# A change to a kernel

A Trainium2 kernel in Tile. Each change is traced through the code before it is run; then its result is given, and at the end why.

## The inputs

From the reference program:

~~~python
kernel_name = 'mk_cond_resid_d1_seqx_r2_26c2ff'
_drawn_inputs = setup_inputs
def setup_inputs(seed: int=0):
    np.random.seed(seed)
    _w = jnp.asarray
    def _rec_inputs():
        import jax
        import jax.numpy as jnp
        _rk = jax.random.key(seed)
        x = -0.000125 + 0.9999 * jax.random.normal(jax.random.fold_in(_rk, 1), (32, 512, 512), jnp.float32)
        _lenS = 512 - jax.random.randint(jax.random.fold_in(_rk, 7), (32,), 0, max(1, 512 // 4) + 1, jnp.int32)
        _lenS2 = 512 - jax.random.randint(jax.random.fold_in(_rk, 8), (32,), 0, max(1, 512 // 4) + 1, jnp.int32)
        cond_1024 = -0.00493535 + 1.00056 * jax.random.normal(jax.random.fold_in(_rk, 11), (32, 512), jnp.float32)
        return (x, cond_1024)
    x, cond_1024 = _rec_inputs()
    def _L0_cond_setup():
        import jax, jax.numpy as jnp
        import numpy as np
        import math
        N, T, D, H = (64, 256, 512, 512)
        def lstm_forward(x, h0, Wx, Wh, b):
            Hd = h0.shape[1]
            xW = jnp.einsum('ntd,dg->ntg', x, Wx) + b
            c0 = jnp.zeros_like(h0)
            def step(carry, xw_t):
                prev_h, prev_c = carry
                a = xw_t + prev_h @ Wh
                i = jax.nn.sigmoid(a[:, :Hd])
                f = jax.nn.sigmoid(a[:, Hd:2 * Hd])
                o = jax.nn.sigmoid(a[:, 2 * Hd:3 * Hd])
                g = jnp.tanh(a[:, 3 * Hd:])
                next_c = f * prev_c + i * g
                next_h = o * jnp.tanh(next_c)
                return ((next_h, next_c), next_h)
            (_, _), hs = jax.lax.scan(step, (h0, c0), jnp.swapaxes(xW, 0, 1))
            return jnp.swapaxes(hs, 0, 1)
        key = jax.random.key(seed)
        k1, k2, k3, k4 = jax.random.split(key, 4)
        x = jax.random.normal(k1, (N, T, D), dtype=jnp.float32)
        h0 = jax.random.normal(k2, (N, H), dtype=jnp.float32)
        Wx = jax.random.normal(k3, (D, 4 * H), dtype=jnp.float32) / math.sqrt(D)
        Wh = jax.random.normal(k4, (H, 4 * H), dtype=jnp.float32) / math.sqrt(H)
        b = jnp.zeros((4 * H,), dtype=jnp.float32)
        return {'x': x, 'h0': h0, 'Wx': Wx, 'Wh': Wh, 'b': b}
    _L0_cond_all = _L0_cond_setup()
    _L0_cond_in = {k: v for k, v in _L0_cond_all.items() if k in ('Wx', 'Wh', 'b')}
    del _L0_cond_all
    return {'x': x, 'cond_1024': cond_1024, 'L0_cond_Wx': _L0_cond_in['Wx'], 'L0_cond_Wh': _L0_cond_in['Wh'], 'L0_cond_b': _L0_cond_in['b']}
def setup_inputs(seed=0):
    import zlib
    import numpy as np
    out = dict(_drawn_inputs(seed))
    spreads = {'L0_cond_b': (0.0, 0.1)}
    factors = {}
    for name, (base, spread) in spreads.items():
        noise = np.random.default_rng([zlib.crc32(name.encode()), seed]).standard_normal(out[name].shape)
        drawn = base * np.exp(spread * noise) if base else spread * noise
        out[name] = jnp.asarray(drawn.astype(out[name].dtype))
    for name, factor in factors.items():
        out[name] = (out[name] * factor).astype(out[name].dtype)
    return out
~~~

## The kernel

This version passes the check below. Parts that the changes do not touch are left out, as marked.

~~~python
from bisect import insort
from contextlib import ExitStack
from itertools import count as count_from
import concourse.bass as bass
import concourse.tile as tile
from concourse import mybir
from concourse._compat import with_exitstack
F32 = mybir.dt.float32
AF = mybir.ActivationFunctionType
PSUM = bass.MemoryType.PSUM
DRAM = bass.MemoryType.DRAM
P = 128
B = 32
T = 512
NJ = 4
G = 4
IFG = 3 * P
ROW = 8
NROWS = T // ROW
C = 256
MO = 4
A_OPS = [('add', 2, 3), ('add', 1, 8), ('add', 0, 9), ('add', 6, 7), ('sub', 11, 0), ('sub', 6, 4), ('sub', 13, 2), ('sub', 12, 1), ('add', 1, 3), ('add', 13, 16), ('add', 5, 8), ('add', 3, 5), ('add', 4, 18), ('sub', 6, 0), ('sub', 4, 11), ('add', 5, 22), ('add', 19, 21), ('sub', 7, 19)]
A_OF = [0, 8, 0, 1, 9, 10, 11, 1, 12, 14, 15, 17, 16, 5, 13, 18, 2, 19, 20, 4, 21, 22, 23, 24, 25, 7]
B_OF = [[(2, 1), (3, 1)], [(6, 1)], [(3, 1), (0, -1)], [(4, 1), (6, 1)], [(0, 1), (6, 1)], [(0, 1)], [(1, 1), (3, 1)], [(4, 1), (7, -1)], [(1, 1), (3, 1), (4, 1), (6, 1), (5, -1), (7, -1)], [(3, 1), (0, -1)], [(4, 1), (6, 1), (5, -1), (7, -1)], [(0, 1), (7, -1)], [(4, 1), (0, -1)], [(5, 1)], [(3, 1), (7, -1)], [(1, 1), (6, 1), (2, -1)], [(2, 1), (6, -1)], [(1, 1), (6, 1), (2, -1), (5, -1)], [(2, 1), (1, -1)], [(1, 1)], [(0, 1), (2, 1), (5, 1), (7, 1), (1, -1), (3, -1), (4, -1), (6, -1)], [(1, 1), (3, 1), (7, -1)], [(7, 1)], [(1, 1), (4, 1), (6, 1), (2, -1), (5, -1), (7, -1)], [(4, 1), (7, -1)], [(5, 1), (7, 1), (1, -1), (3, -1)]]
C_OPS = [('sub', 4, 1), ('sub', 26, 3), ('sub', 26, 5), ('sub', 2, 28), ('sub', 3, 28), ('sub', 0, 29), ('sub', 29, 7), ('sub', 6, 32), ('add', 3, 32), ('sub', 33, 8), ('add', 8, 0), ('sub', 9, 27), ('add', 35, 10), ('sub', 11, 7), ('add', 37, 39), ('add', 27, 12), ('add', 39, 12), ('sub', 14, 40), ('sub', 13, 15), ('sub', 1, 15), ('sub', 16, 44), ('add', 1, 16), ('sub', 46, 17), ('sub', 45, 18), ('add', 13, 19), ('sub', 19, 49), ('sub', 20, 2), ('sub', 52, 42), ('sub', 21, 19), ('add', 6, 54), ('add', 14, 55), ('add', 14, 54), ('add', 53, 22), ('add', 55, 22), ('sub', 23, 17), ('add', 56, 60), ('add', 58, 61), ('add', 24, 61), ('add', 52, 63), ('sub', 63, 36), ('sub', 25, 57), ('sub', 25, 65)]
C_OF = [30, 38, 31, 34, 41, 48, 47, 43, 62, 50, 51, 59, 64, 66, 67, 56]
R = len(A_OF)
PAIR_A_OPS = [('add', 0, 1), ('add', 2, 3), ('add', 0, 3), ('sub', 1, 3), ('sub', 2, 0), ('sub', 5, 0), ('sub', 1, 9)]
PAIR_A_OF = [4, 5, 0, 1, 0, 3, 6, 7, 8, 8, 9, 3, 5, 10]
PAIR_B = [22, 5, 19, 13, 14, 12, 11, 24, 2, 16, 26, 17, 18, 1]
PAIR_C_OPS = [('add', 2, 3), ('add', 0, 4), ('add', 1, 4), ('add', 1, 5), ('add', 0, 5), ('add', 18, 6), ('sub', 16, 6), ('add', 19, 7), ('add', 20, 8), ('add', 2, 10), ('add', 23, 9), ('sub', 24, 11), ('add', 23, 12), ('add', 24, 12), ('add', 26, 13)]
PAIR_C_OF = [21, 14, 28, 15, 17, 25, 27, 22]
B_OF.append([(1, 1), (6, 1), (2, -1)])
PER = ROW * MO
HEAD = 6 * ROW
TAIL = 2 * ROW
NSB = (T - HEAD - TAIL) // PER
END = HEAD + NSB * PER
assert END + TAIL == T
LEAD = 25
NODES = 10
FIXED = 160
ROOM = 4300
FIRST_SUMS = 1200
BETWEEN = 1300
HEAD_ROOM = 5000
FILL_ROOM = 3000
HALF_ROOM = 2000
SPACING = 5
LATE_ORDER = (1, 0, 2, 3, (0, (0, 1)), (0, (2, 3)))
COPIED = (23, 24, 25)
SLACK = [2, 2, 2, 8]
PAIR_SLACK = [2, 6]
AHEAD = 5
RAW_FIRST = 4
def rows_by_use():
    found = []
    def visit(v):
        if v < 2 * MO:
            found.append(v // 2)
        else:
            visit(A_OPS[v - 2 * MO][1])
            visit(A_OPS[v - 2 * MO][2])
    for v in A_OF:
        visit(v)
    return list(dict.fromkeys(found))
ROWS_AT = rows_by_use()
PAIR_ROW = 2
UNITS = (
    [(0, 0), (1, 0)]
    + [(0, j) for j in range(1, NJ)]
    + [(1, j) for j in range(1, NJ)]
    + [(i, j) for i in range(2, PAIR_ROW) for j in range(NJ)]
)
EARLY = 2
RESIDENT = (0, 1, 5)
B_AT = [B_OF.index(b) for b in B_OF]
B_OPS = [
# ... lines 79 to 111 left out
    -26,
    (3, "add", 4, 6),
    -4,
    (4, "add", 0, 6),
    -5,
    (0, "add", 2, 3),
    -1,
]
def check_sums():
    value = {b: {b: 1} for b in range(8)}
    for op in B_OPS:
        if isinstance(op, int):
            continue
        n, how, a, b = op
        total = dict(value[a])
        for block, sign in value[b].items():
            total[block] = total.get(block, 0) + (sign if how == "add" else -sign)
        value[8 + n] = {block: sign for block, sign in total.items() if sign}
    for n, terms in enumerate(B_OF):
        assert len(terms) == 1 or value[8 + B_AT[n]] == dict(terms)
check_sums()
PAIR_AT = len(UNITS)
PAIRS = len(PAIR_A_OF)
SECOND_AT = PAIR_AT + PAIRS
OFF = 16
START_STEP = HEAD - LEAD
START = START_STEP + OFF
UNIT_AT = list(range(len(UNITS)))
def second_begin(n):
    return n + n * (START - SECOND_AT - PAIRS) // PAIRS
def begin(n):
    half, at = divmod(n, R // 2)
    return PER // 2 * half + at + (at >= 5) + (at >= 9)
def streamed(n):
    return len(B_OF[n]) > 1 or B_OF[n][0][0] not in RESIDENT
LAST = START + PER * (NSB - 1) + begin(R - 1)
HALVES = LAST + 3 - OFF
LOAD_AT = (2, 14, 15)
EARLY_SUMS = (
    (12, 2, 5, None, "sub", 4, 0),
    (16, 4, 6, 0, "sub", 2, 6),
    (7, 5, 6.5, 2, "sub", 4, 7),
    (2, 5, 7, 3, "sub", 3, 0),
    (15, 6, 7.5, 1, "sub", 1, 8),
    (17, 7, 8.5, 3, "sub", 9, 5),
    (18, 7, 9, 2, "sub", 2, 1),
    (14, 8, 9.5, None, "sub", 3, 7),
    (11, 8, 10, None, "sub", 0, 7),
)
LATE_SUMS = (
    (0, 16, 18, "add", 2, 3, True),
    (4, 19, 20, "add", 0, 6, True),
    (3, 22, 23, "add", 4, 6, True),
    (10, 25, 26, "sub", 8, 5, False),
    (10, 25, 27, "sub", 8, 7, True),
    (8, 29, 30, "add", 8, 1, False),
    (8, 29, 31, "add", 8, 3, True),
    (6, 33, 34, "add", 1, 3, True),
    (21, 36, 37, "sub", 8, 7, True),
    (25, 39, 40, "sub", 5, 8, True),
    (23, 44, 45, "sub", 8, 2, False),
    (23, 44, 46, "add", 8, 1, True),
    (20, 48, 49, "sub", 0, 8, False),
    (20, 48, 50, "sub", 8, 3, True),
)
RELOADS = ((42, 10),)
SINGLES = ((23, 22, 7), (24, 1, 6))
RELEASES = ((26, 4), (27, 6), (40, 7), (51, 2), (51, 3))
ROWS_IN = (0, 1, 2, 10)
DIRECT = (14, 12, 11)
EARLY_SINGLES = (1, 22)
XW_AT = 11
LATE_ROW = END // ROW
LATE_END = END + ROW + 4
LATE_AT = [LAST + 2 + SPACING * u for u in range(NJ + 2)]
LATE_PLAN = (
    ((1, 0), (1, 1), (5, 0)),
    ((5, 1), (6, 0), (6, 1)),
    ((7, 0), (7, 1)),
    ((2, 0), (2, 1), (3, 0)),
    ((3, 1), (4, 0), (4, 1)),
)
FILL_FROM, FILL_TO = LAST + 4, T - 3 + OFF
class Scheme:
    def __init__(self, mo, a_ops, a_of, b_of, c_ops, c_of, begin, late5, copied, slack):
        self.mo, self.a_ops, self.a_of, self.b_of, self.c_ops, self.c_of = mo, a_ops, a_of, b_of, c_ops, c_of
        self.begin, self.late5 = begin, late5
        r = self.r = len(a_of)
        self.node_uses = [a_of.count(v) for v in range(2 * mo + len(a_ops))]
        for _, a, b in a_ops:
            self.node_uses[a] += 1
            self.node_uses[b] += 1
        ready = list(range(r))
        for _, a, b in c_ops:
            ready.append(max(ready[a], ready[b]))
        self.by_ready = {n: [r + i for i in range(len(c_ops)) if ready[r + i] == n] for n in range(r)}
        uses = self.uses = [0] * len(ready)
        self.copied = set()
        for i, (_, a, b) in enumerate(c_ops):
            n = ready[r + i]
            uses[a] += 1
            uses[b] += 1
            for v, other in ((a, b), (b, a)):
                if v < r and (v != n or other == v or n in copied):
                    self.copied.add(v)
        for v in c_of:
            uses[v] += 1
            if v < r:
                self.copied.add(v)
        users = {v: [r + i for i, (_, a, b) in enumerate(c_ops) if v in (a, b)] for v in range(len(ready))}
        at_half = self.at_half = set()
        for v in range(len(ready) - 1, r - 1, -1):
            n = ready[v]
            if (n in c_ops[v - r][1:] and n not in copied) or any(ready[u] == n and u in at_half for u in users[v]):
                at_half.add(v)
        def done_at(n):
            return begin(n) + 4
        limit = self.limit = {}
        for v in range(len(ready) - 1, r - 1, -1):
            n = ready[v]
            limit[v] = min(
                [limit[u] if u not in at_half else done_at(ready[u]) for u in users[v]]
                + [done_at(n) + 1 + slack[at // NJ] for at, u in enumerate(c_of) if u == v]
            )
            if v not in at_half and limit[v] < done_at(n) + 2:
                at_half.add(v)
class Run:
    def __init__(self, scheme, at, row):
        self.scheme, self.at, self.row = scheme, at, row
CYCLE = Scheme(
    MO, A_OPS, A_OF, list(range(R)), C_OPS, C_OF, begin, lambda n: n % (R // 2) in (4, 8, 12), COPIED, SLACK
)
FIRST_PAIR, SECOND_PAIR = (
    Scheme(2, PAIR_A_OPS, PAIR_A_OF, PAIR_B, PAIR_C_OPS, PAIR_C_OF, begin, lambda n: False, (), slack)
    for begin, slack in ((lambda n: n, [2, 2]), (second_begin, PAIR_SLACK))
)
RUNS = [Run(FIRST_PAIR, PAIR_AT, PAIR_ROW), Run(SECOND_PAIR, SECOND_AT, PAIR_ROW + 2)] + [
    Run(CYCLE, START + PER * sb, HEAD // ROW + MO * sb) for sb in range(NSB)
]
AT_FIRST = ((4, (4,)), (3, (2, 3)), (2, (7,)), (0, (1,)), (1, (6,)), (0, (5,)))
IN_STEPS = ((4, (4,)), (2, (7,)), (0, (1,)), (1, (6,)), (0, (5,)), (1, (5,)), (3, (2, 3)))
# ... lines 253 to 264 left out
):
    nc = tc.nc
    const = ctx.enter_context(tc.tile_pool(name="const", bufs=1))
    xpool = ctx.enter_context(tc.tile_pool(name="xpool", bufs=7))
    spool = ctx.enter_context(tc.tile_pool(name="spool", bufs=4))
    rpool = ctx.enter_context(tc.tile_pool(name="rpool", bufs=1))
    upool = ctx.enter_context(tc.tile_pool(name="upool", bufs=1))
    opool = ctx.enter_context(tc.tile_pool(name="opool", bufs=2))
    work = ctx.enter_context(tc.tile_pool(name="work", bufs=1))
    dram = ctx.enter_context(tc.tile_pool(name="dram", bufs=1, space=DRAM))
    psum = ctx.enter_context(tc.tile_pool(name="psum", bufs=1, space=PSUM))
    gates = [psum.tile([P, G * P], F32, name=f"gates_{i}") for i in range(2)]
    accs = [psum.tile([P, 2, C], F32, name=f"acc_{i}") for i in range(2)]
    p5 = psum.tile([P, 2, C], F32, name="p5")
    pps = [psum.tile([P, 2, C], F32, name=f"pp_{i}") for i in range(3)]
    bias_t = const.tile([P, G * NJ], F32, name="bias_t")
    bias_sb = const.tile([P, G * P], F32, name="bias_sb")
    h_init = const.tile([P, NJ, B], F32, name="h_init")
    wh_sb = const.tile([P, NJ, NJ, 2 * C], F32, name="wh_sb")
    raw_sb = const.tile([P, 8, 4, C], F32, name="raw_sb")
    raw = [raw_sb[:, i] for i in range(8)]
    tt_sb = const.tile([P, 8, 4, C], F32, name="tt_sb")
    tt_ = [tt_sb[:, i] for i in range(8)]
    rows, xw, stored = {}, {}, {}
    def load_row(i, a=0, b=ROW, queue=nc.sync):
        if i not in rows:
            rows[i] = xpool.tile([P, ROW, NJ, B], F32, name=f"row_{i}", tag="row")
        queue.dma_start(
            out=rows[i][:, a:b].rearrange("p t q b -> p (t q b)"),
            in_=x[i][:, a * P : b * P],
        )
    xr = {}
    def load_residual(t):
        m = xr[t] = xr[t + 1] = opool.tile([P, 2, NJ, B], F32, name=f"xr_{t}", tag="xr")
        i, a = divmod(t, ROW)
        nc.sync.dma_start(
            out=m.rearrange("p t q b -> p (t q b)"),
            in_=x[i][:, a * P : (a + 2) * P],
        )
    load_row(0, 0, 4, nc.scalar)
    load_row(0, 4, 8, nc.scalar)
    c_init = work.tile([P, P], F32, name="c_init", tag="c", bufs=2)
# ... lines 307 to 321 left out
    def t_pair(j):
        w, t = raw_sb[:, j::NJ], tt_sb[:, j::NJ]
        return [
            lambda: nc.vector.tensor_sub(t[:, :, 0::3], w[:, :, 1::2], w[:, :, 0:2]),
            lambda: nc.vector.tensor_sub(t[:, :, 1], w[:, :, 3], t[:, :, 0]),
            lambda: nc.vector.tensor_sub(t[:, :, 2], w[:, :, 2], t[:, :, 1]),
        ]
    def t_sums(i):
        w, t = raw[i], tt_[i]
        return [
            lambda: nc.vector.tensor_sub(t[:, 0::3], w[:, 1::2], w[:, 0:2]),
            lambda: nc.vector.tensor_sub(t[:, 1], w[:, 3], t[:, 0]),
            lambda: nc.vector.tensor_sub(t[:, 2], w[:, 2], t[:, 1]),
        ]
    def raw_factor(i, s):
        return raw[i][:, {1: 0, 2: 2, 3: 3}[s]] if s in (1, 2, 3) else tt_[i][:, {4: 2, 5: 0, 6: 1, 7: 3}[s]]
    PLACE = {1: (0, 0), 5: (0, 1), 6: (0, 2), 4: (1, 0), 7: (1, 1), 2: (1, 2), 3: (1, 3)}
    kept = {
        n: (
            dram.tile([P, 3 * C], F32, name=f"keep_a_{n}"),
            dram.tile([P, 4 * C], F32, name=f"keep_b_{n}"),
        )
        for n in range(len(B_OF))
        if streamed(n) and B_AT[n] == n
    }
    def keep(n, parts):
        a, b = kept[n]
        if len(parts) == 2:
            nc.sync.dma_start(out=a, in_=parts[0].rearrange("p n c -> p (n c)"))
            nc.sync.dma_start(out=b, in_=parts[1].rearrange("p n c -> p (n c)"))
            return
        a, b = (t.rearrange("p (n c) -> p n c", c=C) for t in kept[n])
        for to, part in zip((a[:, 0:1], a[:, 1:3], b[:, 0:2], b[:, 2:4]), parts):
            nc.sync.dma_start(out=to, in_=part)
    def parts_of(i):
        return raw[i][:, 0:1], tt_[i][:, 0:2], tt_[i][:, 2:4], raw[i][:, 2:4]
    def ring(n, name):
        return (
            rpool.tile([P, 3, C], F32, name=f"wa_{name}", tag="wa", bufs=3),
            rpool.tile([P, 4, C], F32, name=f"wb_{name}", tag="wb", bufs=4),
        )
    def views(t):
        a, b = t
        return (a[:, 0:1], a[:, 1:3]) + ((b[:, 0:2], b[:, 2:4]) if b is not None else ())
    def sources(u):
        return parts_of(u) if isinstance(u, int) else u if len(u) == 4 else views(u)
    def combine(engine, to, how, a, b, parts):
        for part in parts:
            fn = engine.tensor_add if how == "add" else engine.tensor_sub
            fn(sources(to)[part], sources(a)[part], sources(b)[part])
    state = {}
    A_PART, B_PART, WHOLE = (0, 1), (2, 3), (0, 1, 2, 3)
    scratch = []
    def scratch_tile(i):
        return xpool.tile([P, ROW, NJ, B], F32, name=f"scratch_{i}", tag="row").rearrange("p t q b -> p (t q b)")
    def scratch_set(a, b):
        return a.rearrange("p (n c) -> p n c", c=C)[:, 0:3], b.rearrange("p (n c) -> p n c", c=C)
    late, stored_sums = [], set()
    def keep_now(n, t):
        keep(n, sources(t) if isinstance(t, int) else t)
        stored_sums.update((n, half) for half in range(2))
    def make(n, at, by, to, how, a, b, keeps=True):
        done = []
        def part(k):
            t = to()
            combine(nc.vector, t, how, a() if callable(a) else a, b() if callable(b) else b, (k,))
            done.append(k)
            if keeps and len(t) == 4:
                dst = kept[n][k // 2].rearrange("p (n c) -> p n c", c=C)
                nc.sync.dma_start(out=dst[:, ((0, 1), (1, 3), (0, 2), (2, 4))[k][0] : ((0, 1), (1, 3), (0, 2), (2, 4))[k][1]], in_=t[k])
            elif keeps and k % 2:
                nc.sync.dma_start(out=kept[n][k // 2], in_=t[k // 2].rearrange("p n c -> p (n c)"))
            if keeps and k % 2:
                stored_sums.add((n, k // 2))
        for k in range(4):
            push(
                by + k / 8,
                (1 if k == 0 else 2) * C,
                lambda k=k: part(k),
                lambda _, k=k: state["window"] >= at and len(done) == k,
            )
    def in_ring(n):
        job = jobs[PAIR_AT + PAIR_B.index(n)]
        def to():
            if not hasattr(job, "ring"):
                job.ring = ring(None, f"make_{n}")
            return job.ring
        return to
    S = [lambda i=i: scratch[i] for i in range(5)]
    def reload(n, t):
        for to, k in zip(t, kept[n]):
            nc.sync.dma_start(out=to.rearrange("p n c -> p (n c)"), in_=k)
    def head(v):
        state["window"] = v
        if v == 2:
            tiles = []
            for i in range(2):
                k = PAIR_ROW + 1 + i
                rows[k] = xpool.tile([P, ROW, NJ, B], F32, name=f"row_{k}", tag="row")
                tiles.append(scratch_tile(i))
            unit_free.append(rows[PAIR_ROW + 2].rearrange("p (h t) q b -> p h (t q b)", h=2))
            scratch.extend(ring(None, name) for name in ("early_0", "early_1"))
            in_ring(12)()
            extra.append(tiles[0].rearrange("p (h c) -> p h c", h=2))
            scratch.append(scratch_set(tiles[1], tiles[0]))
            spread = [upool.tile([P, 2, C], F32, name=f"early_{i}", tag="xw", bufs=4) for i in range(4)]
            scratch.append((spread[0][:, 0:1], *spread[1:]))
            late.append(tiles[1])
            for args in EARLY_SUMS:
                n, at, by, to, how, a, b = args
                make(n, at, by, S[to] if isinstance(to, int) else in_ring(n), how, *(u if u < 8 else S[u - 8] for u in (a, b)))
        if v == PAIR_AT + 4:
            pair_free.extend(
                spool.tile([P, 2, 2 * C], F32, name=f"slot_h{i}", tag="sums", bufs=2) for i in range(2)
            )
        if v == PAIR_AT + 5:
            pair_free.extend(t for t in unit_free if any(t is u for u in spare + pair_slots))
            pair_free.append(extra[0])
        if v == OFF:
            scratch.append(scratch_set(late[0], scratch_tile(2)))
            for n, at, by, how, a, b, keeps in LATE_SUMS:
                make(n, at, by, S[4], how, *(u if u < 8 else S[4] for u in (a, b)), keeps)
        for at, n in RELOADS:
            if v == at:
                reload(n, scratch[4])
        for at, n, i in SINGLES:
            if v == at:
                keep_now(n, i)
        for at, i in RELEASES:
            if v == at:
                free.extend(as_slot(t[i]) for t in (raw, tt_))
        if v == SECOND_AT + 8:
            assert len(pair_free) == 6
            pair_free[:] = [t for t in pair_free if t is not extra[0]]
            for t in pair_free:
                if any(t is u for u in pair_slots):
                    node_free.extend(pair[:, e] for pair, u in zip(node_pairs[3:], pair_slots) if u is t for e in range(2))
                else:
                    free.append(t)
            pair_free.clear()
    def inner_sums(a, s):
        v = nc.vector
        return [s[:, g] for g in range(4)], [
            lambda: v.tensor_add(s[:, 0], a(1, 0), a(1, 1)),
            lambda: v.tensor_sub(s[:, 1], s[:, 0], a(0, 0)),
            lambda: v.tensor_sub(s[:, 2], a(0, 0), a(1, 0)),
            lambda: v.tensor_sub(s[:, 3], a(0, 1), s[:, 1]),
        ]
    def block(src):
        return lambda g, e: src[:, 4 * g : 4 * g + 4, e]
    def raw_block(i, k):
        return rows[i][:, :, 2 * k : 2 * k + 2]
    due, order = [], count_from(0)
    def push(window, columns, fn, ready):
        insort(due, (window, next(order), columns, fn, ready))
    def run_due(v, room):
        i = spent = 0
        while i < len(due):
            window, _, columns, fn, ready = due[i]
            if window > v and (columns + FIXED > room - spent or not ready(v)):
                i += 1
                continue
            assert ready(window)
            due.pop(i)
            fn()
            spent += columns + FIXED
            i = 0
        return spent
    nodes, node_uses = {}, {}
    node_pairs = [const.tile([P, 2, ROW, 2, B], F32, name=f"nodes_{i}") for i in range(NODES // 2)]
    node_free = [pair[:, e] for pair in node_pairs[:3] for e in range(2)]
    def node(sb, v):
        if v < 2 * sb.scheme.mo:
            return raw_block(sb.row + v // 2, v % 2)
        return nodes[sb, v]
    def node_done(sb, v):
        if v < 2 * sb.scheme.mo:
            return
        node_uses[sb, v] -= 1
        if node_uses[sb, v] == 0:
            node_free.append(nodes.pop((sb, v)))
    def push_sums(job, sb, n):
        mo, a_ops, a_of = sb.scheme.mo, sb.scheme.a_ops, sb.scheme.a_of
        def want(v):
# ... lines 506 to 511 left out
            def make():
                dst = nodes[sb, v] = node_free.pop(0)
                fn = nc.vector.tensor_add if how == "add" else nc.vector.tensor_sub
                fn(dst, node(sb, a), node(sb, b))
                node_done(sb, a)
                node_done(sb, b)
            push(
                job.w,
                4 * P,
                make,
                lambda _: len(node_free) > 0 and all(u < 2 * mo or (sb, u) in nodes for u in (a, b)),
            )
        want(a_of[n])
        s = job.sums = [None] * 4
        def push_sum(i, fn):
            def go():
                s[i] = spool.tile([P, 4, B], F32, name=f"s{i}_{sb.at}_{n}", tag=f"s{i}", bufs=(4, 6, 4, 4)[i])
                fn(nc.vector, block(node(sb, a_of[n])))
            push(
                job.w + i,
                P,
                go,
                lambda v: v + 1 >= job.w + i
                and (a_of[n] < 2 * mo or (sb, a_of[n]) in nodes)
                and (i % 2 == 0 or s[i // 2] is not None),
            )
        push_sum(0, lambda v, a: v.tensor_add(s[0], a(1, 0), a(1, 1)))
# ... lines 539 to 541 left out
    def left(a, s, sums):
        if s in (1, 2, 4):
            return a(*{1: (0, 0), 2: (0, 1), 4: (1, 1)}[s])
        return sums[{5: 0, 6: 1, 7: 2, 3: 3}[s]]
    jobs = {}
    count = 0
    def new_job(w, late5=False):
        nonlocal count
        job = Job()
        job.w, job.w5 = w, w + late5
        job.acc = accs[w % 2][:, w // 2 % 2]
        job.pp = pps[2 * count % 3], pps[(2 * count + 1) % 3]
        count += 1
        jobs[w] = job
        return job
    def product(job, s, part=None):
        early = job.w < EARLY
        first = gates[job.w].rearrange("p (n c) -> p n c", c=C) if early else job.pp[0]
# ... lines 560 to 568 left out
        for m, (a, w) in enumerate(job.factors(s)):
            if part not in (None, m):
                continue
            for t in range(4):
# ... lines 573 to 580 left out
    def products(v):
        for late, ss in AT_FIRST if v < OFF else IN_STEPS:
            job = jobs.get(v - late)
            for s in ss if job and job.w < LATE_AT[0] else ():
                if job.w < EARLY and s not in (4, 7):
# ... lines 586 to 588 left out
                if s == 4:
                    job.release()
        for late, parts in enumerate(LATE_PLAN):
            job = jobs.get(v - late)
            for s, part in parts if job and job.w >= LATE_AT[0] else ():
                product(job, s, part)
# ... lines 595 to 608 left out
    def evacuate_at_first(v):
        finish_halves(v)
        second_sum(v)
        third_sum(v)
        job = jobs.get(v - 1)
        if job and job.w >= EARLY:
            copy_first(job)
            copy_fifth(job)
    def finish_halves(v):
        taken = 0
        for half, late in ((1, 5), (0, 4)):
            job = jobs.get(v - late)
            if job:
                taken += job.finish(half)
        return taken
    def second_sum(v):
        job = jobs.get(v - 2)
        if not job or job.w < EARLY:
            return 0
        nc.vector.tensor_add(job.pu[:, 1], job.acc, job.p5)
        return C + FIXED
    def third_sum(v):
        job = jobs.get(v - 3)
        if not job:
            return 0
        if job.w >= EARLY:
            nc.scalar.copy(job.pp[0], job.pu)
        nc.scalar.copy(job.pp[1][:, 0], job.acc)
        nc.vector.tensor_add(job.pp[1][:, 1], job.acc, job.p5)
        return C + FIXED
    def copy_first(job):
        job.pu = upool.tile([P, 2, C], F32, name=f"pu_{job.w}", tag="pu", bufs=4)
        nc.scalar.copy(job.pu[:, 0], job.acc)
    def copy_fifth(job):
        job.p5 = upool.tile([P, C], F32, name=f"p5_{job.w}", tag="p5", bufs=4)
        nc.scalar.copy(job.p5, p5[:, job.w if job.w < EARLY else 0])
    spare = [const.tile([P, 2, 2 * C], F32, name="slot")]
# ... lines 646 to 651 left out
    def as_slot(t):
        return t.rearrange("p (h n) c -> p h (n c)", h=2)
    def store(i, j, f):
        if i not in stored:
            stored[i] = dram.tile([ROW, P, 2 * C], F32, name=f"xw_{i}", tag="xw", bufs=8)
        to = stored[i].rearrange("(g t) p c -> t p g c", g=2)
        for t in range(4):
            nc.sync.dma_start(out=to[t, j * B : (j + 1) * B], in_=f[t * B : (t + 1) * B])
    def store_half(i, h, js, f):
        if i not in stored:
            stored[i] = dram.tile([ROW, P, 2 * C], F32, name=f"xw_{i}", tag="xw", bufs=8)
        to = stored[i].rearrange("(u g t) p c -> u t p g c", u=2, g=2)
        for at, j in enumerate(js):
            for t in range(2):
                lo = (2 * at + t) * B
                nc.sync.dma_start(out=to[h, t, j * B : (j + 1) * B], in_=f[lo : lo + B])
    def half_block(src, h):
        return lambda g, e: src[:, 4 * h + 2 * g : 4 * h + 2 * g + 2, e]
    def half_factors(i, h, js, made):
        return lambda s: [
            (left(half_block(raw_block(i, k), h), s, made[k]), [raw_factor(NJ * k + j, s) for j in js])
            for k in range(2)
        ]
    def finish_unit(job, i, j, pool=unit_free):
        def finish(half):
# ... lines 677 to 683 left out
            if half:
                if isinstance(j, tuple):
                    store_half(i, *j, job.f)
                else:
                    store(i, j, job.f)
                pool.append(job.f)
            return 0
        return finish
    sums, left_uses, moved = {}, {}, set()
    def last_use(sb, v):
        c = sb.scheme
        return [u for u in (c.c_ops[v - c.r][1:] if v >= c.r else ()) if left_uses.get((sb, u)) == 1 and u not in c.c_of]
    def slot(sb, v):
        ends = last_use(sb, v)
        if ends:
            sums[sb, v] = sums[sb, ends[0]]
            moved.add((sb, ends[0]))
        else:
            sums[sb, v] = sb.pool.pop(0)
        left_uses[sb, v] = sb.scheme.uses[v]
    def used(sb, v):
        if (sb, v) in left_uses:
            left_uses[sb, v] -= 1
            if left_uses[sb, v] == 0:
                f = sums.pop((sb, v))
                if (sb, v) not in moved:
                    sb.pool.append(f)
    def put_out(sb, v):
        for at, u in enumerate(sb.scheme.c_of):
            if u == v:
                i, j = divmod(at, NJ)
                store(sb.row + i, j, sums[sb, v])
                used(sb, v)
    def add(c, v):
        return nc.vector.tensor_add if c.c_ops[v - c.r][0] == "add" else nc.vector.tensor_sub
    def finish_late(job, i, j):
        finish = finish_unit(job, i, j, free)
        def both(half):
            return finish(0) + finish(1) if half else 0
        return both
    def finish_product(job, sb, n):
        c = sb.scheme
        def finish(half):
# ... lines 727 to 731 left out
            def source(v):
                return pp if v == n else sums[sb, v][:, half]
# ... lines 734 to 747 left out
            for v in c.by_ready[n]:
# ... lines 749 to 751 left out
                def go(v=v):
                    _, a, b = c.c_ops[v - c.r]
                    slot(sb, v)
                    add(c, v)(sums[sb, v], sums[sb, a], sums[sb, b])
                    used(sb, a)
                    used(sb, b)
                    put_out(sb, v)
                push(
                    sb.at + c.limit[v] - 0.5,
                    8 * P,
                    go,
                    lambda at, v=v: all((sb, u) in sums for u in c.c_ops[v - c.r][1:])
                    and (last_use(sb, v) or len(sb.pool) > (at < sb.at + c.limit[v] - 0.5)),
                )
            return taken
        return finish
    def flat(bank):
        return bank if len(bank.shape) == 2 else bank.rearrange("p n c -> p (n c)")
    def direct(t, bank, qs=range(4), cols=slice(0, 2 * C)):
        i, a = divmod(t, ROW)
# ... lines 772 to 782 left out
    def keep_direct(t, bank, room):
        xw[t] = room
        nc.vector.tensor_add(xw[t], flat(bank), bias_sb)
    pieces = [(t, q, e) for t in range(LATE_END, T) for q in range(NJ) for e in (slice(0, C), slice(C, 2 * C))]
    whole, given = [], [0, 0]
    total = len(pieces) + len(LATE_AT) * sum(len(parts) for parts in LATE_PLAN)
    tail_banks = accs[(LATE_AT[0] + 1) % 2], pps[(2 * (len(UNITS) + 2 * PAIRS + R * NSB) + 2) % 3]
    def tail_room():
        if not node_free:
            f = free.pop(0)
            node_free.extend(f[:, e].rearrange("p (t e b) -> p t e b", t=ROW, e=2) for e in range(2))
        return node_free.pop(0).rearrange("p t e b -> p (t e b)")
    def tail_products(v):
# ... lines 796 to 802 left out
        while pieces and given[0] < goal:
# ... lines 804 to 806 left out
            if q == NJ - 1 and cols.stop == 2 * C:
                whole.append(t)
    def fill_bias(t):
        xw[t] = upool.tile([P, G * P], F32, name=f"xw_{t}", tag="xw", bufs=4)
        nc.scalar.copy(xw[t], bias_sb)
    def load_xw(t):
        i, a = divmod(t, ROW)
        nc.gpsimd.dma_start(out=xw[t], in_=stored[i][a], accum_op=mybir.AluOpType.add)
    halves = gates[HALVES % 2], gates[(HALVES + 1) % 2]
    HP = P // 2
    def half(a, m):
        return a.rearrange("p (g u) -> p g u", u=P)[:, :, m * HP : (m + 1) * HP]
    def bank_half(m):
        return halves[m][:, 0 : G * HP].rearrange("p (g u) -> p g u", u=HP)
    def seed_half(t, m):
        if t < T:
            nc.scalar.copy(bank_half(m), half(xw[t], m))
    def seed_first(t):
        if t == HALVES:
            seed_half(t, 0)
        elif t < HALVES:
            nc.scalar.copy(gates[t % 2][:, 0:IFG], xw[t][:, 0:IFG])
    def seed_last(t):
        if t == HALVES:
            seed_half(t, 1)
        elif t < HALVES:
            nc.scalar.copy(gates[(t + 1) % 2][:, IFG:], xw[t][:, IFG:])
    state.update(c=c_init, ht=h_init)
    ig = work.tile([P, P], F32, name="ig")
    def h_part(t):
        for g, cols in ((gates[t % 2], slice(0, IFG)), (gates[(t + 1) % 2], slice(IFG, G * P))):
            for k in range(NJ):
                for j in range(NJ):
                    nc.tensor.matmul(
                        g[j * B : (j + 1) * B, cols],
                        state["ht"][:, k, :],
                        wh_sb[:, k, j, cols],
                        start=False,
                        stop=True,
                        skip_group_check=True,
                    )
    def h_halves(t):
        for ks in ((0, 1), (2, 3)):
            for m in range(2):
                for k in ks:
                    for j in range(NJ):
                        nc.tensor.matmul(
                            bank_half(m)[j * B : (j + 1) * B],
                            state["ht"][:, k, :],
                            half(wh_sb[:, k, j], m),
                            start=False,
# ... lines 858 to 860 left out
    def x_last():
        state["x"] = work.tile([P, P], F32, name="x_last")
        nc.vector.transpose(state["x"], xr[T - 1][:, 1].rearrange("p q b -> p (q b)"))
    def cell(t):
        n, tt = divmod(t, ROW)
        s = work.tile([P, G, P], F32, name=f"s_{t}", tag="s")
        fc = work.tile([P, P], F32, name=f"fc_{t}", tag="fc")
        c = work.tile([P, P], F32, name=f"c_{t}", tag="c", bufs=2)
        tc_t, h = ig, fc
        ht = work.tile([P, NJ, B], F32, name=f"ht_{t}", tag="ht", bufs=3)
# ... lines 871 to 874 left out
        nc.scalar.activation(s[:, 3], o, AF.Sigmoid)
        nc.vector.tensor_mul(fc, s[:, 1], state["c"])
        nc.vector.tensor_mul(ig, s[:, 0], s[:, 2])
        nc.vector.tensor_add(c, fc, ig)
        nc.scalar.activation(tc_t, c, AF.Tanh)
        nc.vector.tensor_mul(h, s[:, 3], tc_t)
        nc.vector.transpose(ht.rearrange("p q b -> p (q b)"), h)
        state["c"], state["ht"] = c, ht
        put_step(t)
    def cell_halves(t):
        n, tt = divmod(t, ROW)
        s = work.tile([P, G, P], F32, name=f"s_{t}", tag="s")
        fc = work.tile([P, P], F32, name=f"fc_{t}", tag="fc")
        c = work.tile([P, P], F32, name=f"c_{t}", tag="c", bufs=2)
        ht = work.tile([P, NJ, B], F32, name=f"ht_{t}", tag="ht", bufs=3) if t < T - 1 else None
        us = [slice(m * HP, (m + 1) * HP) for m in range(2)]
        def gates_of(m):
            g, u = bank_half(m), us[m]
            nc.scalar.activation(s[:, 0:2, u], g[:, 0:2], AF.Sigmoid)
            nc.scalar.activation(s[:, 2, u], g[:, 2], AF.Tanh)
            nc.scalar.activation(s[:, 3, u], g[:, 3], AF.Sigmoid)
        def sums_of(m):
            u = us[m]
            nc.vector.tensor_mul(fc[:, u], s[:, 1, u], state["c"][:, u])
            nc.vector.tensor_mul(ig[:, u], s[:, 0, u], s[:, 2, u])
            nc.vector.tensor_add(c[:, u], fc[:, u], ig[:, u])
        def end_of(m):
            u = us[m]
            nc.vector.tensor_mul(fc[:, u], s[:, 3, u], ig[:, u])
            if t == T - 1:
                nc.vector.tensor_add(ig[:, u], fc[:, u], state["x"][:, u])
            else:
                nc.vector.transpose(ht[:, 2 * m : 2 * m + 2].rearrange("p q b -> p (q b)"), fc[:, u])
# ... lines 908 to 924 left out
        end_of(1)
        state["c"], state["ht"] = c, ht
        put_step(t)
    def put_step(t):
        n, tt = divmod(t, ROW)
        ht = state["ht"]
        if tt % 2 == 0:
            state["oc"] = opool.tile([P, 2, NJ, B], F32, name=f"oc_{t}", tag="oc")
        (nc.gpsimd if t < T - 3 else nc.vector).tensor_add(state["oc"][:, tt % 2], xr[t][:, tt % 2], ht)
        if tt % 2 == 1 or t == T - 2:
            m = tt % 2 + 1
            nc.sync.dma_start(
                out=out[n][:, (tt + 1 - m) * P : (tt + 1) * P],
                in_=state["oc"][:, 0:m].rearrange("p t q b -> p (t q b)"),
            )
    for u, (i, j) in zip(UNIT_AT, UNITS):
        job = new_job(u)
        job.kind = (i, j)
    for run in RUNS:
        for n in range(run.scheme.r):
            job = new_job(run.at + run.scheme.begin(n), run.scheme.late5(n))
            job.kind = (run, n)
    for w, j in zip(LATE_AT, LATE_ORDER):
        job = new_job(w, True)
        job.kind = (None, j)
        job.acc, job.pp = jobs[LATE_AT[0]].acc, jobs[LATE_AT[0]].pp
    head_sums = {}
    def prepare(v):
        job = jobs.get(v)
        ops = []
        if job is None or job.w >= PAIR_AT:
            return ops
        i, j = job.kind
        x = lambda g, e: rows[i][:, 4 * g : 4 * g + 4, e::2]
        if i not in head_sums:
            both = spool.tile([P, 4, 4, 2, B], F32, name=f"s_h{i}", tag="sums", bufs=2)
            head_sums[i], ops = inner_sums(x, both)
        job.factors = lambda s: [
            (left(x, s, head_sums[i])[:, :, k], raw_factor(NJ * k + j, s)) for k in range(2)
        ]
        job.finish = finish_unit(job, i, j)
        job.release = lambda: None
        return ops
    later = [w for w in sorted(jobs) if w >= PAIR_AT]
    def announce(v):
        while later and later[0] <= v + AHEAD:
            job = jobs[later.pop(0)]
            describe(job, *job.kind)
    def describe_half(job, h, js):
        row = LATE_ROW + 1
        if not late_half:
            def begin():
                f = free.pop(0).rearrange("p k (g t b) -> p k g t b", g=8, t=2)
                for k in range(2):
                    made, more = inner_sums(half_block(raw_block(row, k), h), f[:, k, 0:4])
                    late_half.append(made)
                    half_ops.extend(more)
                half_ops.pop(0)()
            for m in range(8):
                push(
                    job.w - 3 + m / 4,
                    P // 2,
                    lambda m=m: begin() if m == 0 else half_ops.pop(0)(),
                    lambda v, m=m: v >= job.w - 3 and (len(half_ops) == 8 - m or m == 0),
                )
        job.factors = lambda s: half_factors(row, h, js, late_half)(s)
        job.finish = finish_late(job, row, (h, js))
    late_half, half_ops = [], []
    def describe_late(job, j):
        def make(i):
            def begin():
                if not late_pairs:
                    assert len(node_free) == NODES
                    node_free.clear()
                    late_pairs.extend(node_pairs)
                tt_[i] = late_pairs.pop(0).rearrange("p m t e b -> p (m t e b)").rearrange("p (n c) -> p n c", c=C)
                ops.extend(t_sums(i))
                ops.pop(0)()
            ops = []
            late_made[i] = []
            for m, columns in enumerate((2 * C, C, C)):
                def go(m=m):
                    (begin if m == 0 else ops.pop(0))()
                    late_made[i].append(m)
                push(
                    job.w - 2 + 0.75 * m,
                    columns,
                    go,
                    lambda v, m=m: v >= LAST + 4 and len(late_made[i]) == m,
                )
        if isinstance(j, tuple):
# ... lines 1016 to 1020 left out
        if job.w == LATE_AT[0]:
            def both():
                f = free.pop(0).rearrange("p k (g t b) -> p k g t b", g=4, t=4)
                for k in range(2):
                    head_sums[LATE_ROW, k], more = inner_sums(block(raw_block(LATE_ROW, k)), f[:, k])
                    late_ops.extend(more)
                late_ops.pop(0)()
            for m in range(8):
                push(
                    job.w - 2 + m / 4,
                    P,
                    lambda m=m: both() if m == 0 else late_ops.pop(0)(),
                    lambda v, m=m: v >= job.w - 2 and (len(late_ops) == 8 - m or m == 0),
                )
        job.factors = lambda s: [
# ... lines 1036 to 1039 left out
    def describe(job, sb, n):
        if sb is None:
            describe_late(job, n)
            return
        factor = B_AT[sb.scheme.b_of[n]]
        job.factor, job.kept = factor, kept.get(factor)
        direct = sb.scheme is FIRST_PAIR and factor in DIRECT
        if direct or factor in EARLY_SINGLES and sb.scheme in (FIRST_PAIR, SECOND_PAIR) and job.w < SECOND_AT + 4:
            job.kept = None
        if direct:
            right = lambda s: job.ring[PLACE[s][0]][:, PLACE[s][1]]
        elif job.kept is None:
            right = lambda s: raw_factor(B_OF[factor][0][0], s)
        else:
# ... lines 1054 to 1060 left out
    def fetch(v):
        job = jobs.get(v + 2)
        if job and LATE_AT[0] > job.w >= PAIR_AT and job.kept:
            assert {(job.factor, 0), (job.factor, 1)} <= stored_sums, (v, job.factor)
            job.ring = [rpool.tile([P, 3, C], F32, name=f"wa_{job.w}", tag="wa", bufs=3), None]
            nc.sync.dma_start(out=job.ring[0].rearrange("p n c -> p (n c)"), in_=job.kept[0])
        job = jobs.get(v)
        if job and LATE_AT[0] > job.w >= PAIR_AT and job.kept:
            job.ring[1] = rpool.tile([P, 4, C], F32, name=f"wb_{job.w}", tag="wb", bufs=4)
# ... lines 1070 to 1072 left out
        for i in [i for i in range(8) if i not in RESIDENT][2 * (v - LAST) - 2 : 2 * (v - LAST)] if v > LAST else ():
# ... lines 1074 to 1076 left out
            else:
                raw[i] = rpool.tile([P, 4, C], F32, name=f"raw_again_{i}", tag="wb", bufs=4)
# ... lines 1079 to 1084 left out
    with tc.manual_schedule():
        warm = work.tile([P, G, P], F32, name="warm", tag="s")
# ... lines 1087 to 1093 left out
                z.unsqueeze(1).to_broadcast([P, times, z.shape[1]]),
                start=True,
                stop=True,
            )
        made = [prepare(v) for v in range(EARLY)]
        first, second = jobs[0], jobs[1]
        parts = [t_sums(i) for i in (0, NJ)]
        for k in range(2):
            product(first, 1, k)
            product(first, 2, k)
        copy_first(first)
        for op in parts[0]:
            op()
        made[0].pop(0)()
        parts[1].pop(0)()
        made[0].pop(0)()
        parts[1].pop(0)()
        product(first, 5)
        copy_fifth(first)
        product(first, 6)
        made[0].pop()()
        product(first, 3)
        product(second, 1)
        copy_first(second)
        product(second, 2)
        nc.vector.tensor_add(first.pu[:, 1], first.acc, first.p5)
        parts[1].pop()()
        made[0].pop()()
        for op in (*made[1][:2], made[1][3], made[1][2]):
            op()
        product(second, 5)
        copy_fifth(second)
        product(second, 6)
        product(second, 3)
        more = [op for j in range(1, NJ) for op in t_pair(j)]
        more.pop(0)()
        nc.vector.tensor_add(second.pu[:, 1], second.acc, second.p5)
        for v in range(EARLY, OFF):
            head(v)
            if v == NJ + 2:
                nc.vector.transpose(
                    bias_sb.rearrange("p (m l) -> p m l", l=B),
                    bias_t.unsqueeze(2).to_broadcast([P, G * NJ, B]),
                )
            if v == XW_AT - 1:
                for t in range(4):
                    fill_bias(t)
            announce(v)
            if v == XW_AT:
                for t in range(3):
                    load_xw(t)
            run_due(v + 1, 0)
            evacuate_at_first(v)
            for op in prepare(v):
                op()
            for op in more[: NJ + EARLY - v - (v == EARLY)]:
                more.pop(0)()
            run_due(v + 1, FILL_ROOM if v < PAIR_AT else 0)
            products(v)
            fetch(v)
        seed_first(0)
        seed_last(0)
        seed_first(1)
        for k in range(T):
            if k % 2 == 0 and k + 2 < T:
                load_residual(k + 2)
            (h_part if k < HALVES else h_halves)(k)
            v = k + OFF
            if v < START + 14:
                head(v)
            announce(v)
            for op in prepare(v):
                op()
            room = HEAD_ROOM if v < START - 4 else ROOM if k < HALVES - 1 else HALF_ROOM
            run_due(v, room - evacuate(v, room))
            products(v)
            tail_products(v)
            if k + 3 < LATE_END:
                load_xw(k + 3)
            fetch(v)
            if k == T - 2:
                x_last()
            if k + 4 < LATE_END:
                fill_bias(k + 4)
            (cell if k < HALVES else cell_halves)(k)
            seed_first(k + 2)
            seed_last(k + 1)
        assert not due
_INS = ["x", "cond_1024", "L0_cond_Wx", "L0_cond_Wh", "L0_cond_b"]
def _laid_out(name, a):
    import numpy as _np
    if name == "x":
        a = a.reshape(B, NROWS, ROW, NJ, NJ, B).transpose(1, 3, 5, 2, 4, 0).reshape(NROWS, P, ROW * P)
    elif name == "cond_1024":
        a = a.reshape(B, NJ, NJ, B).transpose(1, 3, 2, 0).reshape(P, P)
# ... lines 1189 to 1198 left out
def kernel(**inputs):
# ... lines 1200 to 1206 left out
    for name in _INS:
        a = _laid_out(name, _np.asarray(inputs[name]))
        arrays[f"in_{name}_dram"] = a
        args.append(nc.dram_tensor(f"in_{name}_dram", a.shape, _mybir.dt.from_np(a.dtype), kind="ExternalInput").ap())
    args.append(nc.dram_tensor("out_0_dram", (NROWS, P, ROW * P), F32, kind="ExternalOutput").ap())
# ... lines 1212 to 1221 left out
~~~

## The check

Each version is built for the chip and then run in the instruction-level simulator with its race detector on. The run must end, and the outputs must be finite and agree with the reference within bounds. A version can fail by a data race, a semaphore race, a deadlock, NaN or inf, wrong values, a read of memory that it has not written, or a refusal by the build. The simulator fills memory that was never written with NaN and refuses most reads of bytes that still belong to an earlier tile. Tile gives a tile its slot at its first write; tiles of one tag take their slots in the order in which the code first writes them, while other ready work may be reordered; a deadlock over slots is found when the kernel is built.

## Change 1, to the kernel above

~~~diff
--- before.py
+++ after.py
@@ -26,9 +26,9 @@
 C_OF = [30, 38, 31, 34, 41, 48, 47, 43, 62, 50, 51, 59, 64, 66, 67, 56]
 R = len(A_OF)
 PAIR_A_OPS = [('add', 0, 1), ('add', 2, 3), ('add', 0, 3), ('sub', 1, 3), ('sub', 2, 0), ('sub', 5, 0), ('sub', 1, 9)]
-PAIR_A_OF = [4, 5, 0, 1, 0, 3, 6, 7, 8, 8, 9, 3, 5, 10]
-PAIR_B = [22, 5, 19, 13, 14, 12, 11, 24, 2, 16, 26, 17, 18, 1]
-PAIR_C_OPS = [('add', 2, 3), ('add', 0, 4), ('add', 1, 4), ('add', 1, 5), ('add', 0, 5), ('add', 18, 6), ('sub', 16, 6), ('add', 19, 7), ('add', 20, 8), ('add', 2, 10), ('add', 23, 9), ('sub', 24, 11), ('add', 23, 12), ('add', 24, 12), ('add', 26, 13)]
+PAIR_A_OF = [4, 5, 0, 3, 0, 6, 1, 10, 7, 8, 8, 9, 3, 5]
+PAIR_B = [22, 5, 19, 12, 14, 11, 13, 1, 24, 2, 16, 26, 17, 18]
+PAIR_C_OPS = [('add', 2, 6), ('add', 0, 4), ('add', 1, 4), ('add', 1, 3), ('add', 0, 3), ('add', 18, 5), ('sub', 16, 5), ('add', 19, 8), ('add', 20, 9), ('add', 2, 11), ('add', 23, 10), ('sub', 24, 12), ('add', 23, 13), ('add', 24, 13), ('add', 26, 7)]
 PAIR_C_OF = [21, 14, 28, 15, 17, 25, 27, 22]
 B_OF.append([(1, 1), (6, 1), (2, -1)])
 PER = ROW * MO
@@ -153,9 +153,9 @@
     (7, 5, 6.5, 2, "sub", 4, 7),
     (2, 5, 7, 3, "sub", 3, 0),
     (15, 6, 7.5, 1, "sub", 1, 8),
-    (17, 7, 8.5, 3, "sub", 9, 5),
+    (14, 7, 8.5, None, "sub", 3, 7),
     (18, 7, 9, 2, "sub", 2, 1),
-    (14, 8, 9.5, None, "sub", 3, 7),
+    (17, 8, 9.5, 3, "sub", 9, 5),
     (11, 8, 10, None, "sub", 0, 7),
 )
 LATE_SUMS = (
@@ -180,7 +180,7 @@
 ROWS_IN = (0, 1, 2, 10)
 DIRECT = (14, 12, 11)
 EARLY_SINGLES = (1, 22)
-XW_AT = 11
+XW_AT = 12
 LATE_ROW = END // ROW
 LATE_END = END + ROW + 4
 LATE_AT = [LAST + 2 + SPACING * u for u in range(NJ + 2)]
@@ -376,12 +376,14 @@
         return xpool.tile([P, ROW, NJ, B], F32, name=f"scratch_{i}", tag="row").rearrange("p t q b -> p (t q b)")
     def scratch_set(a, b):
         return a.rearrange("p (n c) -> p n c", c=C)[:, 0:3], b.rearrange("p (n c) -> p n c", c=C)
-    late, stored_sums = [], set()
+    late, stored_sums, sums_made = [], set(), []
     def keep_now(n, t):
         keep(n, sources(t) if isinstance(t, int) else t)
         stored_sums.update((n, half) for half in range(2))
     def make(n, at, by, to, how, a, b, keeps=True):
         done = []
+        ahead = sums_made[:]
+        sums_made.append(done)
         def part(k):
             t = to()
             combine(nc.vector, t, how, a() if callable(a) else a, b() if callable(b) else b, (k,))
@@ -398,7 +400,7 @@
                 by + k / 8,
                 (1 if k == 0 else 2) * C,
                 lambda k=k: part(k),
-                lambda _, k=k: state["window"] >= at and len(done) == k,
+                lambda _, k=k: state["window"] >= at and len(done) == k and all(len(d) == 4 for d in ahead),
             )
     def in_ring(n):
         job = jobs[PAIR_AT + PAIR_B.index(n)]
@@ -450,7 +452,7 @@
         for at, i in RELEASES:
             if v == at:
                 free.extend(as_slot(t[i]) for t in (raw, tt_))
-        if v == SECOND_AT + 8:
+        if v == SECOND_AT + 6:
             assert len(pair_free) == 6
             pair_free[:] = [t for t in pair_free if t is not extra[0]]
             for t in pair_free:
@@ -1135,13 +1137,11 @@
                     bias_sb.rearrange("p (m l) -> p m l", l=B),
                     bias_t.unsqueeze(2).to_broadcast([P, G * NJ, B]),
                 )
-            if v == XW_AT - 1:
-                for t in range(4):
-                    fill_bias(t)
+            if XW_AT <= v + 1 < XW_AT + 4:
+                fill_bias(v + 1 - XW_AT)
             announce(v)
-            if v == XW_AT:
-                for t in range(3):
-                    load_xw(t)
+            if XW_AT <= v < XW_AT + 3:
+                load_xw(v - XW_AT)
             run_due(v + 1, 0)
             evacuate_at_first(v)
             for op in prepare(v):
~~~

### Trace

1. The diff in order.
 - `PAIR_A_OF`, `PAIR_B`, `PAIR_C_OPS` reorder the 14 products of the pair scheme.
 - `EARLY_SUMS` swaps 17 and 14, with their `at` and `by`.
 - `XW_AT` goes from 11 to 12.
 - `sums_made` and `ahead` make each `make` wait for all earlier ones.
 - The hand-over of `pair_free` moves from window 30 to 28.
 - `fill_bias` and `load_xw` are spread over windows (upool tag `xw`, 4 slots).

2. Is the reorder the same algebra? As (A,B), the old products are 3:(1,13), 5:(3,12), 6:(6,11), 7:(7,24), up to 12:(5,18) and 13:(10,1). The new ones are 3:(3,12), 5:(6,11), 6:(1,13), 7:(10,1), 8:(7,24), 9:(8,2), 10:(8,16), 11:(9,26), 12:(3,17), 13:(5,18). The map is 3→6, 5→3, 6→5, 13→7, 7..12→8..13. Under it (2,3)→(2,6), (1,5)→(1,3), (0,5)→(0,3), (18,6)→(18,5), (16,6)→(16,5), (19,7)→(19,8), (20,8)→(20,9), (2,10)→(2,11), (23,9)→(23,10), (24,11)→(24,12), (23,12)→(23,13), (24,12)→(24,13), (26,13)→(26,7). Every entry matches the new text. Indices from 14 up stay, so `PAIR_C_OF` stays right.

3. Windows. `UNITS` has 8 entries, so `PAIR_AT`=8, `SECOND_AT`=22, `START`=23+16=39. First-pair jobs sit at 8..21. `second_begin` gives 0,1,2,3,4,6,7,8,9,10,12,13,14,15, hence 22..37.

4. Are direct factors made in time? Factors 12, 14, 11 are now read at windows 11, 12, 13. `AT_FIRST` issues s=1 and 5 at the job's own window. Deadlines: 12 by 5.375, 14 by 8.875, 11 by 10.375. `run_due(v + 1, 0)` forces 11's last part at v=10. All come before the reads.

5. Can `ahead` make `assert ready(window)` fail? It needs every earlier list entry done. The `by` ranges, each up to +0.375, are 5, 6, 6.5, 7, 7.5, 8.5, 9, 9.5, 10, and late ones 18, 20, 23, 26, 27, 30, 31 up to 50: monotone. `due` is sorted by window, so earlier ones run first. For `at`: 14 is forced from v=8 with at 7, 17 from v=9 with at 8. The late `at` values all precede `by`, and `head` runs until v=52. No assertion there.

6. Does the swap spoil scratch values? 17 reads `S[1]` (sum 15) and raw 5, and writes `S[3]`, where sum 2 was kept. 18 writes `S[2]`; 14 writes its own ring. Nothing between them overwrites `S[1]`. The kept DMAs of 2 and 7 read before the overwrite, and Tile tracks that dependency.

7. Ring slots, `wa` with 3 and `wb` with 4. First writes of `wa` are early_0, early_1 and make_12 in some order. make_14 then needs a fourth: early_0 ends with sum 15, which `ahead` puts before 14. make_11 needs a fifth: early_1 ends with 17, also before it. VectorE order therefore contains no cycle. The next `wa` is for job 16 at v=14; make_12's last `wa` read is s=6 at v=12. Jobs 17 and 18 follow at v=15 and 16, after make_14 (v=13) and make_11 (v=14). For `wb`, make_14 takes the fourth slot, make_11 early_0's, job 16 early_1's, job 17 at v=17 make_12's (s=4 at v=15), job 18 make_14's (v=16), job 19 make_11's (v=17). Each is read out first.

8. Factor 1 moved from n=13 to n=7. First pair: window 15, below 26, so raw block 6 is read, released only at 27. Second pair: window 30, so the kept copy is fetched at v=28; `SINGLES` stored it at 24. Factors 17 and 18 move nowhere in the window sense that breaks the `stored_sums` assertion: both are stored by v=9.

9. `xw`. Sum 17, the last user of `spread`, is forced through at v=9. `fill_bias` runs for t=0..3 at v=11..14, `load_xw` for 0..2 at v=12..14. The main loop begins with `load_xw(3)` and `fill_bias(4)`; 3 was filled at 14, and `xw[0]` has been seeded by then. Row 0's units lie at 0, 2, 3, 4 and end by v=9, so `stored[0]` is complete before the first accumulate.

10. First-pair slots. Six come in at v=12 and 13, as the assertion counts. Held: copies of 0, 1, 2 (v=12..14); at v=15, 17 and 18 make 5. At v=16 half 1 runs first, freeing 17, and 15 and 16 reuse the slots of 0 and 1: 4. Then 3, 4 with sum 14, 4 with the copy of 7, down to 2 after 22, 3 with 10, 4 with 25, and 2 (26 and 7) at v=26. The peak of 5 fits.

11. Is `assert len(pair_free) == 6` still met at v=28? The old last op 28 read product 13 and was done with it at v=26. Now 28=(26,7), ready at n=13, naming no fresh product: not in `at_half`. Its limit is 17+1+2=20, which is not below 19. It is pushed for 8+20-0.5=27.5, so it is forced only at v=28, after `head(28)`. The assertion therefore depends on the op running early at v=26 or 27.

12. Room at v=26 and 27 is `HEAD_ROOM`=5000 less what `evacuate` takes; the op costs 1024+160=1184 and is ready since `last_use` finds a slot. Ahead of it in order stand the parts of sum 10: 416+3·672=2432 for each of two sums, both startable from v=25, and sums at 288 each with some nodes at 672. Evacuation's own sums take roughly 2000 at v=26: 672 for each half summed in `finish`, 416 for each of `second_sum` and `third_sum`. `run_due` also tries a smaller later item when one does not fit, so only real lack of room blocks it. With three windows from v=25 the sums of 10 mostly go ahead, leaving a slot by v=27 plausible but not proved; `evacuate` and parts of `finish_product` are left out.

13. Why the earlier hand-over matters: the second pair now takes 17 and 18 at v=29, five slots, where releases at 26 and 27 give four. Slots passed at 28 cover it. Nodes: the peak around n=7 is 10, 9, 5, 6, 7, 8, just the first six, and pushes wait for `node_free`.

14. Second pair's op 28 has its limit at 22+22-0.5=43.5, forced at 44; row 4's first load is t=32 at k=29, v=45. First pair's is stored by v=28 and row 2's load comes at v=29. Program order gives Tile the dependency.

15. Weighing: the algebra, ring order, `xw` order and deadlines close. The riskiest place is the count of six at window 28, which hangs on op 28 fitting into 5000 columns at v=26 or 27; if it does not, the build stops on that assertion. The riskiest new access otherwise, make_14 into early_0's slot, is closed by `all(len(d) == 4 for d in ahead)`. A pass is expected.

Verdict before the run: it passes the check (chance of passing: 77 in 100).

### Result

The version passed the check. It also gave the right result on a Trainium2 chip.

## Why change 1 passed

A near version deadlocked:

~~~text
DeadlockException: Deadlock detected!
Tile wa_make_11_760 (needed by I-762, InstTensorTensor from kernel.py::371) is waiting for a slot of tag 'wa' of pool 'rpool' (bufs=3); all of that tag's slots are held by wa_early_1_304, wa_make_12_306, wa_make_14_623.
If the tiles on a line above must be live at the same time, raise bufs= for their tag or give some of them another tag.
  line 1210, in kernel: with _tile.TileContext(nc) as tc:
~~~

From that version to this one (the hunks that bear on the fault; 3 others are left out):

~~~diff
--- before.py
+++ after.py
@@ -156,6 +156,6 @@
     (14, 7, 8.5, None, "sub", 3, 7),
     (18, 7, 9, 2, "sub", 2, 1),
-    (11, 8, 9.5, None, "sub", 0, 7),
-    (17, 8, 10, 3, "sub", 9, 5),
+    (17, 8, 9.5, 3, "sub", 9, 5),
+    (11, 8, 10, None, "sub", 0, 7),
 )
 LATE_SUMS = (
@@ -377,5 +377,5 @@
     def scratch_set(a, b):
         return a.rearrange("p (n c) -> p n c", c=C)[:, 0:3], b.rearrange("p (n c) -> p n c", c=C)
-    late, stored_sums = [], set()
+    late, stored_sums, sums_made = [], set(), []
     def keep_now(n, t):
         keep(n, sources(t) if isinstance(t, int) else t)
@@ -383,4 +383,6 @@
     def make(n, at, by, to, how, a, b, keeps=True):
         done = []
+        ahead = sums_made[:]
+        sums_made.append(done)
         def part(k):
             t = to()
@@ -399,5 +401,5 @@
                 (1 if k == 0 else 2) * C,
                 lambda k=k: part(k),
-                lambda _, k=k: state["window"] >= at and len(done) == k,
+                lambda _, k=k: state["window"] >= at and len(done) == k and all(len(d) == 4 for d in ahead),
             )
     def in_ring(n):
~~~

The easiest place to break was tag `wa`, three slots. `early_0`, `early_1` and make_12's tile take them first. Sum 15 is the last to read `early_0`, so make_14 gets that slot. make_11 needs `early_1`'s, and `early_1` is read last by sum 17, `(17, 8, 9.5, 3, "sub", 9, 5)`, where operand 9 is `S[1]`. make_12 and make_14 are held until their products, which come later still.

In the near version sum 11 stood at 9.5 and sum 17 at 10. Both are ready from window 8, where `run_due(v + 1, FILL_ROOM if v < PAIR_AT else 0)` gives no room, so each part runs when forced, in `by` order: all of 11 and the first part of 17 at v=9, the other three parts of 17 at v=10. All of 11 came before 17 on VectorE. The message fits: make_11's tile waits while `wa_early_1`, `wa_make_12` and `wa_make_14` hold every slot. The reader that would free the first stands behind the waiter.

This version has 17 at 9.5 and 11 at 10, and `all(len(d) == 4 for d in ahead)` fixes that order whatever the room; the `by` values alone already give it here. The kernel before the change had 17 at 8.5, finished by v=8. The deciding rule, that a tile's first write waits for a slot, comes from the check's statement and the message.

The trace in hindsight. Step 7 decided it: "early_1 ends with 17, also before it" is the link the near version cut. Step 15 ranked another risk first, the count of six at window 28. Recounted, op 28 is pushed at 8+20-0.5=27.5 and would be forced only after `head(28)`, so the doubt was sound; the pass shows `assert len(pair_free) == 6` held, and the build got past it. Steps 10, 12 and 13 rested partly on left-out lines of `evacuate` and `finish_product`. The passing chip run supports the reordered algebra of step 2.

To carry over. When a list of sums that fill pooled tiles is reordered inside `tc.manual_schedule()`, name for each new tile the slot it must inherit and check that the old tile's last reader, where it is on the same engine, is issued earlier.
